# A change to a kernel

A Trainium2 kernel in raw Bass. Each change is traced through the code before it is run; then its result is given, and at the end why.

## The inputs

From the reference program:

~~~python
kernel_name = 'mk_seq_postln_d2_jaxref_r8_4fcd9f'
~~~

The reference program's inputs, by name, type and shape:

~~~text
L0_attn_x: float32 [4, 512, 128]
L0_attn_W_qkv: float32 [384, 128]
L0_attn_W_out: float32 [128, 128]
L0_ffn_shared_w1: float32 [512, 128]
L0_ffn_shared_w2: float32 [128, 512]
L0_ffn_experts_w1: float32 [8, 512, 128]
L0_ffn_experts_w2: float32 [8, 128, 512]
L0_ffn_gate_w: float32 [8, 128]
L1_attn_norm_w: float32 [128]
L1_attn_W_in: float32 [128, 512]
L1_attn_conv_w: float32 [256, 1, 4]
L1_attn_W_x: float32 [256, 96]
L1_attn_W_dt: float32 [64, 256]
L1_attn_b_dt: float32 [256]
L1_attn_A_log: float32 [256, 16]
L1_attn_D_param: float32 [256]
L1_attn_W_out: float32 [256, 128]
L1_ffn_w_router: float32 [128, 8]
L1_ffn_w_gate: float32 [8, 128, 512]
L1_ffn_w_up: float32 [8, 128, 512]
L1_ffn_w_down: float32 [8, 512, 128]
L1_ffn_ws_gate: float32 [128, 512]
L1_ffn_ws_up: float32 [128, 512]
L1_ffn_ws_down: float32 [512, 128]
~~~

## The kernel

This version passes the check below. Parts that the changes do not touch are left out, as marked.

~~~python
import numpy as np
import concourse.bass as bass
from concourse import mybir
from contextlib import ExitStack, contextmanager
F32 = mybir.dt.float32
BF16 = mybir.dt.bfloat16
I32 = mybir.dt.int32
U32 = mybir.dt.uint32
ALU = mybir.AluOpType
ACT = mybir.ActivationFunctionType
AXX = mybir.AxisListType.X
ds = bass.ds
P = 128
D = 128
NB = 4
S = 512
QT = S // P
T = NB * S
NT = T // P
NE = 8
HID = 512
HB = HID // P
ROUTED = (2 * T + NE * (P - 1)) // P
SLOTS = NT + ROUTED
ROWS = SLOTS * P
EI = 256
EH = EI // P
NS = 16
KC = 4
DTR = 64
BC = 2 * NS
LN_EPS = 1e-5
RMS_EPS = 1e-6
SCALE = float(D) ** -0.5
NEVER = -3.0e38
class Steps:
    def __init__(self, eng, sem):
        self.eng, self.sem, self.n = eng, sem, 0
    def mark(self, ins):
        ins.then_inc(self.sem, 1)
        self.n = self.n + 1
    def link(self, ins):
        self.mark(ins)
        self.eng.wait_ge(self.sem, self.n)
    @contextmanager
    def loop(self, lo, hi, per):
        base = self.n
        with self.eng.Fori(0, hi - lo) as i:
            self.n = base + i * per
            yield i + lo
        self.n = base + (hi - lo) * per
class Share:
    def __init__(self, sem, base):
        self.sem, self.base = sem, base
    def at(self, n):
        return self.sem, n + self.base
def build(nc, a, out):
    ctx = ExitStack()
    with ctx:
        def sb(name, shape, dt=F32):
            return ctx.enter_context(nc.sbuf_tensor(name, shape, dt))
        def sem(name):
            return ctx.enter_context(nc.semaphore(name))
        xs = nc.dram_tensor("xs", (ROWS, D), F32).ap()
        ys = nc.dram_tensor("ys", (ROWS, D), F32).ap()
        x_all = sb("x_all", [P, T])
        ident = sb("ident", [P, P])
        ones = sb("ones", [P, P])
        before = sb("before", [P, P])
# ... lines 70 to 99 left out
        logits = sb("logits", [P, NT, NE])
        rank8 = sb("rank8", [P, NE]); rank8i = sb("rank8i", [P, NE], I32)
        slot_row = sb("slot_row", [P, ROUTED]); slot_rowi = sb("slot_rowi", [P, ROUTED], I32)
        eq = sb("eq", [P, NT, NE]); sc = sb("sc", [P, NT, NE]); l2 = sb("l2", [P, NT, NE])
        oh = [sb(f"oh{k}", [P, NT, NE]) for k in range(2)]
        mm = [sb(f"mm{k}", [P, NT]) for k in range(2)]
        ms = [sb(f"ms{k}", [P, NT]) for k in range(2)]
        mask = sb("mask", [P, NT, NE])
        gap = sb("gap", [P, NT]); egap = sb("egap", [P, NT]); den = sb("den", [P, NT]); zsum = sb("zsum", [P, NT])
        gates = [sb(f"gates{k}", [P, NT]) for k in range(2)]
        carry = sb("carry", [P, NE, NT])
        tot = sb("tot", [P, NE, NT]); incl = sb("incl", [P, NE, NT])
        cnt_i = sb("cnt_i", [P, NE], I32); cnt = sb("cnt", [P, NE]); ends = sb("ends", [P, NE]); offs = sb("offs", [P, NE])
        pos = sb("pos", [P, NT, NE]); posk = sb("posk", [P, NT, NE]); posf = [sb(f"posf{k}", [P, NT]) for k in range(2)]
        rows = [sb(f"rows{k}", [P, NT], U32) for k in range(2)]
        past = sb("past", [P, ROUTED, NE]); slot_ef = sb("slot_ef", [P, ROUTED])
        slot_e = sb("slot_e", [P, SLOTS], I32)
# ... lines 117 to 122 left out
        def area(at, *shape):
            n = int(np.prod(shape))
            v = work[:, at:at + n]
            if len(shape) == 2:
                v = v.rearrange("p (a b) -> p a b", a=shape[0])
            return v
# ... lines 129 to 154 left out
        ps = ctx.enter_context(nc.psum_tensor("ps", [P, 8, 512], F32))
        def bank(k, n=512):
            return ps[:, k, 0:n]
        def tile_of(ap, t):
            return ap[:, ds(t * D, D)]
        def tiles(ap):
            return ap.rearrange("p (q d) -> p q d", d=D)
        def layers(name, per_layer):
            s = sem(name)
            return [Share(s, l * per_layer) for l in range(2)]
        def fills(k):
            return (SLOTS - k + 3) // 4
# ... lines 167 to 175 left out
        stats_set = layers("stats_set", NB); rstd_set = layers("rstd_set", NB)
        normed_set = layers("normed_set", NB); kept = layers("kept", NB)
        xs_stored = layers("xs_stored", 16 * NB)
        nT_ps = layers("nT_ps", NB); nT_set = layers("nT_set", NB)
        logit_ps = layers("logit_ps", NB); logits_set = layers("logits_set", NB)
        mask_set = layers("mask_set", 1); count_ps = layers("count_ps", 1)
        gap_set = layers("gap_set", 1); egap_set = layers("egap_set", 1)
        rows_set = layers("rows_set", 1); scattered = layers("scattered", 16 * 2 * NT)
        xin_loaded_ = [layers(f"xin_loaded{k}", 16 * fills(k)) for k in range(4)]
        xin_loaded = [[r[l] for r in xin_loaded_] for l in range(2)]
        x_ps = layers("x_ps", SLOTS); xT_set = layers("xT_set", SLOTS)
        h_ps = layers("h_ps", SLOTS); th_set = layers("th_set", SLOTS)
        hs_set = layers("hs_set", SLOTS); hT_ps = layers("hT_ps", SLOTS)
        hT_set = layers("hT_set", SLOTS); y_ps = layers("y_ps", SLOTS)
# ... lines 190 to 203 left out
        parts_set = sem("parts_set"); dl_ps = sem("dl_ps"); soft_abs = sem("soft_abs"); soft_exp = sem("soft_exp")
        soft_ln = sem("soft_ln"); soft_fix = sem("soft_fix"); du_set = sem("du_set"); delta_set = sem("delta_set")
        b_ps = sem("b_ps"); c_ps = sem("c_ps"); dA_set = sem("dA_set"); cc_set = sem("cc_set")
        dbu_set = sem("dbu_set"); st_set = sem("st_set"); hc_set = sem("hc_set"); y_sum = sem("y_sum")
        yg_set = sem("yg_set"); o_ps = sem("o_ps"); o_added = sem("o_added")
        block = ctx.enter_context(nc.Block())
        LOOP_LO, LOOP_TRIPS = 1, (SLOTS - 3) // 4
        def slot_steps(loop, step):
            for i in range(-2, LOOP_LO):
                step(0, i)
            with loop as m:
                for k in range(4):
                    step(m, LOOP_LO + k)
            for i in range(LOOP_LO + 4 * LOOP_TRIPS, SLOTS + 1):
                step(0, i)
        def valid(i, n=SLOTS):
            return not isinstance(i, int) or 0 <= i < n
        def wait_pos(eng, s, value):
            if isinstance(value, int) and value <= 0:
                return
            eng.wait_ge(*s.at(value))
        @block.sync
        def _(sp):
            def load_seq(b):
                if not isinstance(b, int):
                    sp.wait_ge(xbT_ps, b)
                sp.dma_start(xb, a["x"][ds(b * S, S), :].rearrange("(q p) d -> p q d", p=P)).then_inc(xb_loaded, 16)
            def load_weights(done, *pairs):
                for dst, name in pairs:
                    sp.dma_start(dst[:], a[name]).then_inc(done, 16)
            load_seq(0)
            load_weights(ld_att, (wq, "wq"), (wk, "wk"), (wv, "wv"), (woT, "woT"))
            load_weights(ld_gate, (gate[0], "gate0"), (gate[1], "gate1"))
            sp.dma_start(x_all[:].rearrange("p (t d) -> p t d", d=D),
                         a["x"].rearrange("(t p) d -> p t d", p=P)).then_inc(ld_x, 16)
            with sp.Fori(1, NB) as b:
                load_seq(b)
            load_weights(ld_ss, (norm_w, "norm_w"), (w_in, "w_in"), (conv, "conv"), (w_dtl, "w_dtl"), (w_bc3, "w_bc3"),
                         (w_dt, "w_dt"), (b_dt, "b_dt"), (a_log, "a_log"), (d_par, "d_par"), (w_out, "w_out"))
            def moe(l):
                with sp.Fori(0, NB) as b:
                    sp.wait_ge(*normed_set[l].at(b + 1))
                    sp.dma_start(xs[ds(b * S, S), :].rearrange("(q p) d -> p q d", p=P),
                                 normed[:, :, :]).then_inc(xs_stored[l].sem, 16)
                sp.wait_ge(*xs_stored[l].at(16 * NB))
                def load(i, k):
                    if not isinstance(i, int) or i >= 4:
                        sp.wait_ge(*x_ps[l].at(i - 3))
                    sp.dma_start(xin[k % 4][:, :], xs[ds(i * P, P), :]).then_inc(xin_loaded[l][k % 4].sem, 16)
                for i in range(4):
                    load(i, i)
                with sp.Fori(0, (NT - 4) // 4) as m:
                    for k in range(4):
                        load(m * 4 + (k + 4), k)
                sp.wait_ge(*scattered[l].at(16 * 2 * NT))
                trips = ROUTED // 4
                with sp.Fori(0, trips) as m:
                    for k in range(4):
                        load(m * 4 + (NT + k), k)
                for i in range(NT + 4 * trips, SLOTS):
                    load(i, i)
                if l == 0:
                    load_weights(ld_f1, (wg, "wg"), (wu, "wu"), (wd, "wd"))
                for k in range(4):
                    sp.wait_ge(*ys_stored[l][k].at(16 * fills(k)))
                sp.dma_start(tiles(shared), ys[0:T, :].rearrange("(t p) d -> p t d", p=P)).then_inc(shared_loaded[l].sem, 16)
            moe(0)
            moe(1)
            with sp.Fori(0, NB) as b:
                sp.wait_ge(*layer_out[1].at(b + 1))
                sp.dma_start(out[ds(b * S, S), :].rearrange("(q p) d -> p q d", p=P),
                             tiles(x_all[:, ds(b * S, S)])).then_inc(out_stored, 16)
            sp.wait_ge(out_stored, 16 * NB)
        @block.tensor
        def _(pe):
            mm_ = nc.tensor.matmul
            tr = nc.tensor.transpose
            pe.wait_ge(ld_att, 64)
            mm_(bank(5, P), wq[:, :], wk[:, :], start=True, stop=True).then_inc(w_ps, 1)
            mm_(bank(6, P), wv[:, :], woT[:, :], start=True, stop=True).then_inc(w_ps, 1)
            pe.wait_ge(consts, 4)
            pe.wait_ge(w_set, 2)
            def project(b):
                pe.wait_ge(xb_loaded, b * 16 + 16)
                for q in range(QT):
                    last = tr(ps[:, 6, q * P:(q + 1) * P], xb[:, q, :], ident[:, :])
                last.then_inc(xbT_ps, 1)
                pe.wait_ge(xbT_set, b + 1)
                mm_(bank(5), wqk[:, :], xbT, start=True, stop=True).then_inc(qm_ps, 1)
                for q in range(QT):
                    last = mm_(ps[:, 6, q * P:(q + 1) * P], xbT[:, q * P:(q + 1) * P], wvo[:, :], start=True, stop=True)
                last.then_inc(v_ps, 1)
            def router(l, b):
                pe.wait_ge(*normed_set[l].at(b + 1))
                for q in range(QT):
                    last = tr(ps[:, 5, q * P:(q + 1) * P], normed[:, q, :], ident[:, :])
                last.then_inc(nT_ps[l].sem, 1)
                pe.wait_ge(*nT_set[l].at(b + 1))
                for q in range(QT):
                    last = mm_(ps[:, 6, q * NE:(q + 1) * NE], normT[:, q * P:(q + 1) * P], gate[l][:, :],
                               start=True, stop=True)
                last.then_inc(logit_ps[l].sem, 1)
                pe.wait_ge(*logits_set[l].at(b + 1))
            def attend(b, first, final):
                pe.wait_ge(qmT_set, b + 1)
                for q in range(QT):
                    mm_(bank(q), qmT[:, q * P:(q + 1) * P], xbT, start=True, stop=True).then_inc(scores_ps, 1)
                pe.wait_ge(v_set, b + 1)
                if not final:
                    project(b + 1)
                def turn(q):
                    pe.wait_ge(probs_set, b * QT + (q + 1))
                    if q > 0 or not first:
                        pe.wait_ge(pT_set, b * QT + q)
                    for k in range(QT):
                        last = tr(ps[:, 7, k * P:(k + 1) * P], probs[:, q, k * P:(k + 1) * P], ident[:, :])
                    last.then_inc(pT_ps, 1)
                def context(q):
                    pe.wait_ge(pT_set, b * QT + (q + 1))
                    if q == 0 and not first:
                        pe.wait_ge(ctx_added, b)
                    for k in range(QT):
                        last = mm_(ps[:, 4, q * P:(q + 1) * P], pT[q % 2][:, k * P:(k + 1) * P],
                                   tile_of(v_all, b * QT + k), start=(k == 0), stop=(k == QT - 1))
                    last.then_inc(ctx_ps, 1)
                turn(0)
                for q in range(QT):
                    if q + 1 < QT:
                        turn(q + 1)
                    context(q)
                if not first:
                    router(0, b - 1)
            project(0)
            attend(0, True, False)
            pe.wait_ge(ld_gate, 32)
            with pe.Fori(1, NB - 1) as b:
                attend(b, False, False)
            attend(NB - 1, False, True)
            router(0, NB - 1)
            def moe(l):
                pe.wait_ge(*mask_set[l].at(1))
                flat = mask[:, :, :].rearrange("p t e -> p (t e)")
                mm_(bank(2, NT * NE), before[:, :], flat, start=True, stop=True)
                mm_(bank(3, NT * NE), ones[:, :], flat, start=True, stop=True).then_inc(count_ps[l].sem, 1)
                pe.wait_ge(*rows_set[l].at(1))
                wa, wb, wc = ((w1, None, w2), (wg, wu, wd))[l]
                hbank = (4, 6)
                pe.wait_ge(*((ld_f0, 32), (ld_f1, 48))[l])
                expert = {}
                def expert_of(i, k):
                    if isinstance(i, int):
                        expert.clear()
                        if i < NT:
                            return NE * HID
                        return pe.value_load(slot_e[0:1, i:i + 1], min_val=0, max_val=NE * HID)
                    if k not in expert:
                        expert[k] = pe.value_load(slot_e[0:1, ds(i, 1)], min_val=0, max_val=NE * HID)
                    return expert[k]
                def step(m, k):
                    i = m * 4 + k
                    x, h, t, y = i + 2, i + 1, i, i - 1
                    if valid(x):
                        q = (k + 2) % 4
                        pe.wait_ge(*xin_loaded[l][q].at((m + (k + 2) // 4 + 1) * 16))
                        wait_pos(pe, xT_set[l], x)
                        tr(bank(0, P), xin[q][:, :], ident[:, :]).then_inc(x_ps[l].sem, 1)
                    if valid(h):
                        p = (k + 1) % 2
                        e = expert_of(h, k + 1)
                        pe.wait_ge(*xT_set[l].at(h + 1))
                        wait_pos(pe, hs_set[l], h - 1)
                        last = mm_(bank(hbank[0] + p), xT[p][:, :], wa[:, ds(e, HID)], start=True, stop=True)
                        if wb is not None:
                            last = mm_(bank(hbank[1] + p), xT[p][:, :], wb[:, ds(e, HID)], start=True, stop=True)
                        last.then_inc(h_ps[l].sem, 1)
                        if not isinstance(h, int) and k < 3:
                            expert_of(h + 1, k + 2)
                    if valid(t):
                        p = k % 2
                        pe.wait_ge(*hs_set[l].at(t + 1))
                        wait_pos(pe, hT_set[l], t - 1)
                        for j in range(HB):
                            last = tr(ps[:, 2 + p, j * P:(j + 1) * P], hs[p][:, j * P:(j + 1) * P], ident[:, :])
                        last.then_inc(hT_ps[l].sem, 1)
                    if valid(y):
                        p = (k - 1) % 2
                        e = expert_of(y, k - 1)
                        pe.wait_ge(*hT_set[l].at(y + 1))
                        wait_pos(pe, yout_set[l], y)
                        for j in range(HB):
                            last = mm_(bank(1, D), hT[p][:, j * P:(j + 1) * P], wc[:, ds(e + j * D, D)],
                                       start=(j == 0), stop=(j == HB - 1))
                        last.then_inc(y_ps[l].sem, 1)
                slot_steps(pe.Fori(0, LOOP_TRIPS), step)
# ... lines 398 to 401 left out
            def ss(b, first):
# ... lines 403 to 407 left out
                for h in range(EH):
                    mm_(bank(1 + h), w_in[:, h * P:(h + 1) * P], xnT, start=True, stop=True).then_inc(xi_ps, 1)
                for h in range(EH):
                    mm_(bank(3 + h), w_in[:, EI + h * P:EI + (h + 1) * P], xnT, start=True, stop=True).then_inc(z_ps, 1)
                for h in range(EH):
                    pe.wait_ge(xi_set, b * EH + (h + 1))
# ... lines 414 to 430 left out
                def spread(n, j, p, free):
                    if free:
                        pe.wait_ge(dbu_set, n - 1)
                    mm_(bank(p), sel[:, ds(j * P, P)], parts[:, :], start=True, stop=True).then_inc(b_ps, 1)
                    if free:
                        pe.wait_ge(cc_set, n - 1)
                    mm_(bank(2 + p), sel[:, ds((j + NS) * P, P)], parts[:, :], start=True, stop=True).then_inc(c_ps, 1)
                def add_up(n, p, start, stop):
                    pe.wait_ge(hc_set, n + 1)
                    for h in range(EH):
                        last = mm_(bank(6 + h), ident[:, :], hc[p][:, h, :], start=start, stop=stop)
                    last.then_inc(y_sum, 1)
                def pair(m, spreads, adds, start, stop):
                    for p in range(2):
                        if spreads:
                            spread(b * NS + m * 2 + p, m * 2 + p, p, not (first and isinstance(m, int) and m == 0))
                    for p in range(2):
                        if adds:
                            add_up(b * NS + m * 2 + (p - 2), p, start and p == 0, stop and p == 1)
# ... lines 450 to 467 left out
        def _(act):
            A = nc.scalar.activation
            steps = Steps(act, act_step)
            def cp(dst, src, **kw):
                return A(dst, src, ACT.Copy, **kw)
            act.wait_ge(w_ps, 1)
# ... lines 474 to 476 left out
            def project(b):
                act.wait_ge(xbT_ps, b + 1)
                cp(xbT, bank(6)).then_inc(xbT_set, 1)
            def values(b):
                act.wait_ge(v_ps, b + 1)
                cp(v_all[:, ds(b * S, S)], bank(6)).then_inc(v_set, 1)
            def router(l, b):
                act.wait_ge(*nT_ps[l].at(b + 1))
                cp(normT[:, :], bank(5)).then_inc(nT_set[l].sem, 1)
            def attend(b, first, final):
                def soften(q):
                    act.wait_ge(nmax_set, b * QT + (q + 1))
                    A(probs[:, q, :], bank(q), ACT.Exp, bias=nmx[:, q:q + 1], scale=SCALE,
                      accum_out=rs[:, q:q + 1]).then_inc(probs_set, 1)
                for q in range(QT - 1):
                    soften(q)
                if not final:
                    project(b + 1)
                soften(QT - 1)
                if not final:
                    values(b + 1)
                for q in range(QT):
                    act.wait_ge(pT_ps, b * QT + (q + 1))
                    cp(pT[q % 2], bank(7)).then_inc(pT_set, 1)
                if not first:
                    router(0, b - 1)
# ... lines 503 to 506 left out
            with act.Fori(1, NB - 1) as b:
                attend(b, False, False)
            act.dma_start(w2[:], a["w2"]).then_inc(ld_f0, 16)
            attend(NB - 1, False, True)
            router(0, NB - 1)
            def moe(l):
                act.wait_ge(*gap_set[l].at(1))
                A(egap[:, :], gap[:, :], ACT.Exp).then_inc(egap_set[l].sem, 1)
                if l:
                    act.wait_ge(*gap_set[l].at(2))
                    A(sc[:, :, :], l2[:, :, :], ACT.Exp).then_inc(egap_set[l].sem, 1)
                def step(m, k):
                    i = m * 4 + k
                    h, t, y = i + 1, i, i - 1
                    if valid(h):
                        p = (k + 1) % 2
                        act.wait_ge(*h_ps[l].at(h + 1))
                        wait_pos(act, hs_set[l], h - 1)
                        A(th[p], bank(4 + p), ACT.Tanh, scale=0.5).then_inc(th_set[l].sem, 1)
                    if valid(t):
                        p = k % 2
                        act.wait_ge(*hT_ps[l].at(t + 1))
                        wait_pos(act, y_ps[l], t - 1)
                        cp(hT[p], bank(2 + p)).then_inc(hT_set[l].sem, 1)
                    if valid(y):
                        q = (k - 1) % 4
                        act.wait_ge(*y_ps[l].at(y + 1))
                        wait_pos(act, ys_stored[l][q], (m + (k - 1) // 4) * 16)
                        A(yout[q][:, :], bank(1, D), ACT.Copy, scale=0.5).then_inc(yout_set[l].sem, 1)
                        act.wait_ge(*yout_set[l].at(y + 1))
                        act.dma_start(ys[ds(y * P, P), :], yout[q][:, :]).then_inc(ys_stored[l][q].sem, 16)
                slot_steps(act.Fori(0, LOOP_TRIPS), step)
                with act.Fori(0, NB) as b:
                    act.wait_ge(*var_set[l].at(b + 1))
                    A(srt, mv[:, :, 1], ACT.Sqrt).then_inc(std_set[l].sem, 1)
            moe(0)
            act.wait_ge(ld_ss, 160)
            A(a_neg[:, :], a_log[:, :], ACT.Exp).then_inc(a_set, 1)
            def ss(b):
                act.wait_ge(*layer_out[0].at(NB))
# ... lines 547 to 562 left out
                act.wait_ge(bc_ps, b + 1)
                cp(hi[:, :], ps[0:3 * BC, 5, :]).then_inc(hi_set, 1)
                act.wait_ge(dtl_ps, b + 1)
                cp(dts[0:DTR, :], ps[0:DTR, 0, :]).then_inc(dts_set, 1)
                act.wait_ge(dl_ps, b + 1)
                act.wait_ge(xa_set, b * EH + EH)
# ... lines 569 to 574 left out
                act.wait_ge(act_step, steps.n)
                A(u2, u1, ACT.Exp, scale=-1.0).then_inc(soft_exp, 1)
                act.wait_ge(soft_exp, b + 1)
                A(u1, u2, ACT.Ln, bias=1.0).then_inc(soft_ln, 1)
                act.wait_ge(delta_set, b + 1)
                def state(n, j, p, fresh):
                    if not fresh:
                        act.wait_ge(st_set, n - 1)
                    for h in range(EH):
                        lo = 1 if h else 0
                        last = A(dA[p][:, h, lo:S], delta[:, h, lo:S], ACT.Exp, scale=a_neg[:, ds(j + h * NS, 1)])
                    last.then_inc(dA_set, 1)
                    act.wait_ge(c_ps, n + 1)
                    if not fresh:
                        act.wait_ge(hc_set, n - 1)
                    cp(cc[p], bank(2 + p)).then_inc(cc_set, 1)
# ... lines 591 to 602 left out
        def _(dve):
            V = nc.vector
            steps = Steps(dve, dve_step)
            link = steps.link
            def take_qm(b):
                dve.wait_ge(qm_ps, b + 1)
                V.tensor_copy(qmT, bank(5)).then_inc(qmT_set, 1)
            def take_logits(l, b):
                dve.wait_ge(*logit_ps[l].at(b + 1))
                V.tensor_copy(logits[:].rearrange("p t e -> p (t e)")[:, ds(b * QT * NE, QT * NE)],
                              ps[:, 6, 0:QT * NE]).then_inc(logits_set[l].sem, 1)
            def norm_stats(done):
                for q in range(QT):
                    steps.mark(V.bn_stats(stats[:, q, :], pre[:, q, :]))
                dve.wait_ge(dve_step, steps.n)
                V.tensor_copy(stats_n[:, :], stats[:, :, 0])
                for q in range(QT - 1):
                    V.bn_aggr(mv[:, q, :], stats[:, q, :])
                done(V.bn_aggr(mv[:, QT - 1, :], stats[:, QT - 1, :]))
            NORM_STEPS = QT
            COMBINE_STEPS = 3 * QT - 1 + NORM_STEPS + 2
            def norm_apply(l, b):
                dve.wait_ge(*rstd_set[l].at(b + 1))
                for q in range(QT):
                    last = V.tensor_scalar(normed[:, q, :], pre[:, q, :], mv[:, q, 0:1], rstd[:, q:q + 1],
                                           ALU.subtract, ALU.mult)
                last.then_inc(normed_set[l].sem, 1)
            def reuse(l, b):
                dve.wait_ge(*xs_stored[l].at(b * 16 + 16))
                dve.wait_ge(*kept[l].at(b + 1))
            def attend_norm(b):
                dve.wait_ge(ctx_ps, b * QT + QT)
                for q in range(QT):
                    last = V.scalar_tensor_tensor(out=pre[:, q, :], in0=ps[:, 4, q * P:(q + 1) * P],
                                                  scalar=rinv[:, q:q + 1], in1=tile_of(x_all, b * QT + q),
                                                  op0=ALU.mult, op1=ALU.add)
                last.then_inc(ctx_added, 1)
                dve.wait_ge(ctx_added, b + 1)
                norm_stats(lambda ins: ins.then_inc(stats_set[0].sem, 1))
                norm_apply(0, b)
            ATT_NORM = NORM_STEPS
            def attend(b, first, final):
                for q in range(QT):
                    dve.wait_ge(scores_ps, b * QT + (q + 1))
                    link(V.reduce_max(mx[:, q:q + 1], bank(q), AXX))
                    V.tensor_scalar(nmx[:, q:q + 1], mx[:, q:q + 1], -SCALE, None, ALU.mult).then_inc(nmax_set, 1)
                if not final:
                    take_qm(b + 1)
                if not first:
                    attend_norm(b - 1)
                    take_logits(0, b - 1)
                    reuse(0, b - 1)
                dve.wait_ge(probs_set, b * QT + QT)
                link(V.reciprocal(rinv, rs))
# ... lines 657 to 671 left out
            def moe(l):
                tok_exp = [P, NT, NE]
                def over_e(ap):
                    return ap.unsqueeze(2).to_broadcast(tok_exp)
                def over_t(ap):
                    return ap.unsqueeze(1).to_broadcast(tok_exp)
                dve.wait_ge(*logits_set[l].at(NB))
                src = logits
                for k in range(2):
                    link(V.reduce_max(mm[k][:, :], src[:, :, :], AXX))
                    link(V.tensor_tensor(eq[:, :, :], src[:, :, :], over_e(mm[k][:, :]), ALU.is_equal))
                    link(V.tensor_tensor(sc[:, :, :], eq[:, :, :], over_t(rank8[:, :]), ALU.mult))
                    link(V.reduce_max(ms[k][:, :], sc[:, :, :], AXX))
                    link(V.tensor_tensor(oh[k][:, :, :], sc[:, :, :], over_e(ms[k][:, :]), ALU.is_equal))
                    if k == 0:
                        link(V.scalar_tensor_tensor(out=l2[:, :, :].rearrange("p t e -> p (t e)"),
                                                    in0=oh[0][:, :, :].rearrange("p t e -> p (t e)"), scalar=NEVER,
                                                    in1=logits[:, :, :].rearrange("p t e -> p (t e)"),
                                                    op0=ALU.mult, op1=ALU.add))
                        src = l2
                V.tensor_tensor(mask[:, :, :], oh[0][:, :, :], oh[1][:, :, :], ALU.add).then_inc(mask_set[l].sem, 1)
                V.tensor_tensor(gap[:, :], mm[1][:, :], mm[0][:, :], ALU.subtract).then_inc(gap_set[l].sem, 1)
                if l:
                    V.tensor_tensor(l2[:, :, :], logits[:, :, :], over_e(mm[0][:, :]), ALU.subtract).then_inc(gap_set[l].sem, 1)
                dve.wait_ge(*count_ps[l].at(1))
                link(V.tensor_copy(tot[:, :, :], ps[:, 3, 0:NT * NE].rearrange("p (t e) -> p e t", e=NE)))
                flat = "p e t -> p (e t)"
                link(V.tensor_tensor_scan(incl[:, :, :].rearrange(flat), carry[:, :, :].rearrange(flat),
                                          tot[:, :, :].rearrange(flat), 0.0, ALU.mult, ALU.add))
                link(V.tensor_scalar(cnt_i[:, :], incl[:, :, NT - 1], float(P - 1), None, ALU.add))
                link(V.tensor_scalar(cnt_i[:, :], cnt_i[:, :], 7, None, ALU.arith_shift_right))
                link(V.tensor_scalar(cnt[:, :], cnt_i[:, :], float(P), None, ALU.mult))
                link(V.tensor_tensor_scan(ends[:, :], ones[:, 0:NE], cnt[:, :], float(T), ALU.mult, ALU.add))
                link(V.tensor_tensor(offs[:, :], ends[:, :], cnt[:, :], ALU.subtract))
                link(V.tensor_tensor(incl[:, :, :], incl[:, :, :], tot[:, :, :], ALU.subtract))
                link(V.tensor_tensor(pos[:, :, :], incl[:, :, :].rearrange("p e t -> p t e"),
                                     ps[:, 2, 0:NT * NE].rearrange("p (t e) -> p t e", e=NE), ALU.add))
                link(V.tensor_tensor(pos[:, :, :], pos[:, :, :], over_t(offs[:, :]), ALU.add))
                for k in range(2):
                    link(V.tensor_tensor(posk[:, :, :], pos[:, :, :], oh[k][:, :, :], ALU.mult))
                    link(V.reduce_sum(posf[k][:, :], posk[:, :, :], AXX))
                    link(V.tensor_copy(rows[k][:, :], posf[k][:, :]))
                shp = [P, ROUTED, NE]
                link(V.tensor_tensor(past[:, :, :], slot_row[:, :].unsqueeze(2).to_broadcast(shp),
                                     ends[:, :].unsqueeze(1).to_broadcast(shp), ALU.is_ge))
                link(V.reduce_sum(slot_ef[:, :], past[:, :, :], AXX))
                V.tensor_scalar(slot_e[:, NT:SLOTS], slot_ef[:, :], float(NE - 1), float(HID), ALU.min, ALU.mult).then_inc(rows_set[l].sem, 1)
                dve.wait_ge(*egap_set[l].at(1))
                if l:
                    dve.wait_ge(*egap_set[l].at(2))
                    link(V.reduce_sum(zsum[:, :], sc[:, :, :], AXX))
                    link(V.tensor_scalar(zsum[:, :], zsum[:, :], 1e-8, 1.0, ALU.mult, ALU.add))
                    link(V.tensor_tensor(den[:, :], zsum[:, :], egap[:, :], ALU.add))
                else:
                    link(V.tensor_scalar(den[:, :], egap[:, :], 1.0, None, ALU.add))
                link(V.reciprocal(gates[0][:, :], den[:, :]))
                link(V.tensor_tensor(gates[1][:, :], gates[0][:, :], egap[:, :], ALU.mult))
                def step(m, k):
                    i = m * 4 + k
                    x, h = i + 2, i + 1
                    if valid(x):
                        p = k % 2
                        dve.wait_ge(*x_ps[l].at(x + 1))
                        wait_pos(dve, h_ps[l], x - 1)
                        V.tensor_copy(xT[p][:, :], bank(0, P)).then_inc(xT_set[l].sem, 1)
                    if valid(h):
                        p = (k + 1) % 2
                        dve.wait_ge(*th_set[l].at(h + 1))
                        wait_pos(dve, hT_ps[l], h - 1)
                        if l:
                            link(V.scalar_tensor_tensor(out=ga[p], in0=th[p], scalar=1.0, in1=bank(4 + p),
                                                        op0=ALU.add, op1=ALU.mult))
                            V.tensor_tensor(hs[p], ga[p], bank(6 + p), ALU.mult).then_inc(hs_set[l].sem, 1)
                        else:
                            V.scalar_tensor_tensor(out=hs[p], in0=th[p], scalar=1.0, in1=bank(4 + p),
                                                   op0=ALU.add, op1=ALU.mult).then_inc(hs_set[l].sem, 1)
                slot_steps(steps.loop(0, LOOP_TRIPS, 4 * l), step)
                dve.wait_ge(*shared_loaded[l].at(16))
                with steps.loop(0, NB // 2, 2 * COMBINE_STEPS) as m:
                    for g in range(2):
# ... lines 752 to 765 left out
                        norm_stats(link)
                        V.tensor_scalar(mv[:, :, 1], mv[:, :, 1], LN_EPS, None, ALU.add).then_inc(var_set[l].sem, 1)
                        dve.wait_ge(*std_set[l].at(b + 1))
                        link(V.reciprocal(rstd[:, :], srt))
# ... lines 770 to 781 left out
            def ss(b, first):
# ... lines 783 to 786 left out
                for h in range(EH):
                    dve.wait_ge(z_th, b * EH + (h + 1))
                    V.scalar_tensor_tensor(out=zs[:, h, :], in0=u2[:, h, :], scalar=1.0, in1=bank(3 + h),
                                           op0=ALU.add, op1=ALU.mult).then_inc(zs_set, 1)
                for h in range(EH):
                    dve.wait_ge(conv_th, b * EH + (h + 1))
                    V.scalar_tensor_tensor(out=xa[:, h, :], in0=u1[:, h, :], scalar=1.0, in1=bank(1 + h),
                                           op0=ALU.add, op1=ALU.mult).then_inc(xa_set, 1)
                dve.wait_ge(hi_set, b + 1)
                r = res[0:3 * BC, :]
# ... lines 797 to 842 left out
            SS_STEPS = 4 + 1 + 1 + EH + NORM_STEPS
# ... lines 844 to 848 left out
        def _(pool):
            G = nc.gpsimd
# ... lines 851 to 872 left out
            def diagonals():
                pool.wait_ge(ld_ss, 160)
                link(G.tensor_scalar(conv[:, :, :], conv[:, :, :], 0.5, None, ALU.mult))
                for h in range(EH):
                    for k in range(KC):
                        G.tensor_scalar(diag[:, h * KC + k, :], ident[:, :], conv[:, h, k:k + 1], None, ALU.mult)\
                            .then_inc(diag_set, 1)
            def norm(l):
                def one(b):
                    if l:
                        ss(b)
                    pool.wait_ge(*stats_set[l].at(b + 1))
                    link(G.tensor_tensor(mv[:, :, 1], mv[:, :, 1], eps[:, 0, :], ALU.add))
                    G.tensor_tensor(rstd[:, :], mv[:, :, 1], half[:, :], ALU.pow).then_inc(rstd_set[l].sem, 1)
                    pool.wait_ge(*normed_set[l].at(b + 1))
                    G.tensor_copy(x_all[:, ds(b * S, S)], normed[:].rearrange("p q d -> p (q d)")).then_inc(kept[l].sem, 1)
# ... lines 889 to 903 left out
                def weigh(n, p, fresh):
                    pool.wait_ge(st_set, n + 1)
                    pool.wait_ge(cc_set, n + 1)
                    if not fresh:
                        pool.wait_ge(y_sum, n - 1)
                    G.tensor_tensor(hc[p], st[p],
                                    cc[p].unsqueeze(1).to_broadcast([P, EH, S]), ALU.mult).then_inc(hc_set, 1)
# ... lines 911 to 915 left out
            def moe(l):
                pool.wait_ge(*rows_set[l].at(1))
                pool.wait_ge(*kept[l].at(NB))
                pool.wait_ge(xs_zeroed, 16)
                for t in range(NT):
                    for k in range(2):
                        G.indirect_dma_start(out=xs, out_offset=bass.IndirectOffsetOnAxis(ap=rows[k][:, t:t + 1], axis=0),
                                             in_=x_all[:, t * D:(t + 1) * D], in_offset=None).then_inc(scattered[l].sem, 16)
                if l == 0:
                    diagonals()
                for k in range(4):
                    pool.wait_ge(*ys_stored[l][k].at(16 * fills(k)))
                for t in range(NT):
                    if t >= 8:
                        pool.wait_ge(*combined[l].at(t // 4 - 1))
                    for k in range(2):
                        G.indirect_dma_start(out=y_k[k][t % 8], out_offset=None, in_=ys,
                                             in_offset=bass.IndirectOffsetOnAxis(ap=rows[k][:, t:t + 1], axis=0))\
                            .then_inc(gathered[l][t % 8].sem, 16)
# ... lines 935 to 938 left out
def kernel(**inputs):
# ... lines 940 to 970 left out
    args = {k: nc.dram_tensor(f"in_{k}", v.shape, mybir.dt.from_np(v.dtype), kind="ExternalInput").ap()
            for k, v in put.items()}
    out = nc.dram_tensor("out", (T, D), F32, kind="ExternalOutput").ap()
# ... lines 974 to 977 left out
~~~

## The check

Each version is built for the chip and then run in the instruction-level simulator with its race detector on. The run must end, and the outputs must be finite and agree with the reference within bounds. A version can fail by a data race, a semaphore race, a deadlock, NaN or inf, wrong values, a read of memory that it has not written, or a refusal by the build. The simulator fills memory that was never written with NaN and refuses most reads of bytes that still belong to an earlier tile. The race detector takes semaphore waits and drains, with what follows from them, as order. Queue order serves between TensorE's matmuls and transposes, except in the row-tile case below; on another engine it does not order a compute instruction's write after an earlier compute instruction's read, whatever the distance. It also counts as data races, when nothing orders them, two engines on one PSUM bank and 32-partition quadrant, reads included; two matmuls from different row tiles of one tiling mode into one bank and quadrant; and two Pool instructions in which different Q7 cores both read or both write the same 16 partitions, the cores being counted from each operand's start partition. A wait on an engine's compute instruction covers its earlier compute instructions. Most reads of SBUF or PSUM bytes last written under another tensor's name are refused, padding included.

## Change 1, to the kernel above

~~~diff
--- before.py
+++ after.py
@@ -179,6 +179,7 @@
         nT_ps = layers("nT_ps", NB); nT_set = layers("nT_set", NB)
         logit_ps = layers("logit_ps", NB); logits_set = layers("logits_set", NB)
         mask_set = layers("mask_set", 1); count_ps = layers("count_ps", 1)
+        counts_taken = layers("counts_taken", 1)
         gap_set = layers("gap_set", 1); egap_set = layers("egap_set", 1)
         rows_set = layers("rows_set", 1); scattered = layers("scattered", 16 * 2 * NT)
         xin_loaded_ = [layers(f"xin_loaded{k}", 16 * fills(k)) for k in range(4)]
@@ -207,7 +208,9 @@
         dbu_set = sem("dbu_set"); st_set = sem("st_set"); hc_set = sem("hc_set"); y_sum = sem("y_sum")
         yg_set = sem("yg_set"); o_ps = sem("o_ps"); o_added = sem("o_added")
         block = ctx.enter_context(nc.Block())
-        LOOP_LO, LOOP_TRIPS = 1, (SLOTS - 3) // 4
+        LOOP_LO = 9
+        LOOP_TRIPS = (SLOTS - 2 - LOOP_LO) // 4
+        COUNT_STEP, EGAP_STEP = 1, 2
         def slot_steps(loop, step):
             for i in range(-2, LOOP_LO):
                 step(0, i)
@@ -216,6 +219,7 @@
                     step(m, LOOP_LO + k)
             for i in range(LOOP_LO + 4 * LOOP_TRIPS, SLOTS + 1):
                 step(0, i)
+        before_ps, tiles_ps = (ps[:, 0, P + k * NT * NE:P + (k + 1) * NT * NE] for k in range(2))
         def valid(i, n=SLOTS):
             return not isinstance(i, int) or 0 <= i < n
         def wait_pos(eng, s, value):
@@ -241,17 +245,21 @@
             load_weights(ld_ss, (norm_w, "norm_w"), (w_in, "w_in"), (conv, "conv"), (w_dtl, "w_dtl"), (w_bc3, "w_bc3"),
                          (w_dt, "w_dt"), (b_dt, "b_dt"), (a_log, "a_log"), (d_par, "d_par"), (w_out, "w_out"))
             def moe(l):
-                with sp.Fori(0, NB) as b:
+                def keep_rows(b):
                     sp.wait_ge(*normed_set[l].at(b + 1))
                     sp.dma_start(xs[ds(b * S, S), :].rearrange("(q p) d -> p q d", p=P),
                                  normed[:, :, :]).then_inc(xs_stored[l].sem, 16)
-                sp.wait_ge(*xs_stored[l].at(16 * NB))
                 def load(i, k):
                     if not isinstance(i, int) or i >= 4:
                         sp.wait_ge(*x_ps[l].at(i - 3))
                     sp.dma_start(xin[k % 4][:, :], xs[ds(i * P, P), :]).then_inc(xin_loaded[l][k % 4].sem, 16)
+                with sp.Fori(0, NB - 1) as b:
+                    keep_rows(b)
+                sp.wait_ge(*xs_stored[l].at(16 * (NB - 1)))
                 for i in range(4):
                     load(i, i)
+                keep_rows(NB - 1)
+                sp.wait_ge(*xs_stored[l].at(16 * NB))
                 with sp.Fori(0, (NT - 4) // 4) as m:
                     for k in range(4):
                         load(m * 4 + (k + 4), k)
@@ -341,14 +349,16 @@
             attend(NB - 1, False, True)
             router(0, NB - 1)
             def moe(l):
-                pe.wait_ge(*mask_set[l].at(1))
-                flat = mask[:, :, :].rearrange("p t e -> p (t e)")
-                mm_(bank(2, NT * NE), before[:, :], flat, start=True, stop=True)
-                mm_(bank(3, NT * NE), ones[:, :], flat, start=True, stop=True).then_inc(count_ps[l].sem, 1)
-                pe.wait_ge(*rows_set[l].at(1))
                 wa, wb, wc = ((w1, None, w2), (wg, wu, wd))[l]
                 hbank = (4, 6)
                 pe.wait_ge(*((ld_f0, 32), (ld_f1, 48))[l])
+                def counts():
+                    pe.wait_ge(*mask_set[l].at(1))
+                    pe.wait_ge(*xT_set[l].at(COUNT_STEP + 2))
+                    flat = mask[:, :, :].rearrange("p t e -> p (t e)")
+                    mm_(before_ps, before[:, :], flat, start=True, stop=True)
+                    mm_(tiles_ps, ones[:, :], flat, start=True, stop=True).then_inc(count_ps[l].sem, 1)
+                    pe.wait_ge(*counts_taken[l].at(1))
                 expert = {}
                 def expert_of(i, k):
                     if isinstance(i, int):
@@ -362,6 +372,10 @@
                 def step(m, k):
                     i = m * 4 + k
                     x, h, t, y = i + 2, i + 1, i, i - 1
+                    if isinstance(m, int) and i == COUNT_STEP:
+                        counts()
+                    if isinstance(m, int) and i == LOOP_LO - 1:
+                        pe.wait_ge(*rows_set[l].at(2))
                     if valid(x):
                         q = (k + 2) % 4
                         pe.wait_ge(*xin_loaded[l][q].at((m + (k + 2) // 4 + 1) * 16))
@@ -376,7 +390,7 @@
                         if wb is not None:
                             last = mm_(bank(hbank[1] + p), xT[p][:, :], wb[:, ds(e, HID)], start=True, stop=True)
                         last.then_inc(h_ps[l].sem, 1)
-                        if not isinstance(h, int) and k < 3:
+                        if not isinstance(h, int) and k < LOOP_LO + 3:
                             expert_of(h + 1, k + 2)
                     if valid(t):
                         p = k % 2
@@ -510,14 +524,17 @@
             attend(NB - 1, False, True)
             router(0, NB - 1)
             def moe(l):
-                act.wait_ge(*gap_set[l].at(1))
-                A(egap[:, :], gap[:, :], ACT.Exp).then_inc(egap_set[l].sem, 1)
-                if l:
-                    act.wait_ge(*gap_set[l].at(2))
-                    A(sc[:, :, :], l2[:, :, :], ACT.Exp).then_inc(egap_set[l].sem, 1)
+                def exp_gaps():
+                    act.wait_ge(*gap_set[l].at(1))
+                    A(egap[:, :], gap[:, :], ACT.Exp).then_inc(egap_set[l].sem, 1)
+                    if l:
+                        act.wait_ge(*gap_set[l].at(2))
+                        A(sc[:, :, :], l2[:, :, :], ACT.Exp).then_inc(egap_set[l].sem, 1)
                 def step(m, k):
                     i = m * 4 + k
                     h, t, y = i + 1, i, i - 1
+                    if isinstance(m, int) and i == EGAP_STEP:
+                        exp_gaps()
                     if valid(h):
                         p = (k + 1) % 2
                         act.wait_ge(*h_ps[l].at(h + 1))
@@ -675,60 +692,79 @@
                     return ap.unsqueeze(2).to_broadcast(tok_exp)
                 def over_t(ap):
                     return ap.unsqueeze(1).to_broadcast(tok_exp)
-                dve.wait_ge(*logits_set[l].at(NB))
-                src = logits
-                for k in range(2):
-                    link(V.reduce_max(mm[k][:, :], src[:, :, :], AXX))
-                    link(V.tensor_tensor(eq[:, :, :], src[:, :, :], over_e(mm[k][:, :]), ALU.is_equal))
-                    link(V.tensor_tensor(sc[:, :, :], eq[:, :, :], over_t(rank8[:, :]), ALU.mult))
-                    link(V.reduce_max(ms[k][:, :], sc[:, :, :], AXX))
-                    link(V.tensor_tensor(oh[k][:, :, :], sc[:, :, :], over_e(ms[k][:, :]), ALU.is_equal))
-                    if k == 0:
-                        link(V.scalar_tensor_tensor(out=l2[:, :, :].rearrange("p t e -> p (t e)"),
-                                                    in0=oh[0][:, :, :].rearrange("p t e -> p (t e)"), scalar=NEVER,
-                                                    in1=logits[:, :, :].rearrange("p t e -> p (t e)"),
-                                                    op0=ALU.mult, op1=ALU.add))
-                        src = l2
-                V.tensor_tensor(mask[:, :, :], oh[0][:, :, :], oh[1][:, :, :], ALU.add).then_inc(mask_set[l].sem, 1)
-                V.tensor_tensor(gap[:, :], mm[1][:, :], mm[0][:, :], ALU.subtract).then_inc(gap_set[l].sem, 1)
-                if l:
-                    V.tensor_tensor(l2[:, :, :], logits[:, :, :], over_e(mm[0][:, :]), ALU.subtract).then_inc(gap_set[l].sem, 1)
-                dve.wait_ge(*count_ps[l].at(1))
-                link(V.tensor_copy(tot[:, :, :], ps[:, 3, 0:NT * NE].rearrange("p (t e) -> p e t", e=NE)))
-                flat = "p e t -> p (e t)"
-                link(V.tensor_tensor_scan(incl[:, :, :].rearrange(flat), carry[:, :, :].rearrange(flat),
-                                          tot[:, :, :].rearrange(flat), 0.0, ALU.mult, ALU.add))
-                link(V.tensor_scalar(cnt_i[:, :], incl[:, :, NT - 1], float(P - 1), None, ALU.add))
-                link(V.tensor_scalar(cnt_i[:, :], cnt_i[:, :], 7, None, ALU.arith_shift_right))
-                link(V.tensor_scalar(cnt[:, :], cnt_i[:, :], float(P), None, ALU.mult))
-                link(V.tensor_tensor_scan(ends[:, :], ones[:, 0:NE], cnt[:, :], float(T), ALU.mult, ALU.add))
-                link(V.tensor_tensor(offs[:, :], ends[:, :], cnt[:, :], ALU.subtract))
-                link(V.tensor_tensor(incl[:, :, :], incl[:, :, :], tot[:, :, :], ALU.subtract))
-                link(V.tensor_tensor(pos[:, :, :], incl[:, :, :].rearrange("p e t -> p t e"),
-                                     ps[:, 2, 0:NT * NE].rearrange("p (t e) -> p t e", e=NE), ALU.add))
-                link(V.tensor_tensor(pos[:, :, :], pos[:, :, :], over_t(offs[:, :]), ALU.add))
-                for k in range(2):
-                    link(V.tensor_tensor(posk[:, :, :], pos[:, :, :], oh[k][:, :, :], ALU.mult))
-                    link(V.reduce_sum(posf[k][:, :], posk[:, :, :], AXX))
-                    link(V.tensor_copy(rows[k][:, :], posf[k][:, :]))
-                shp = [P, ROUTED, NE]
-                link(V.tensor_tensor(past[:, :, :], slot_row[:, :].unsqueeze(2).to_broadcast(shp),
-                                     ends[:, :].unsqueeze(1).to_broadcast(shp), ALU.is_ge))
-                link(V.reduce_sum(slot_ef[:, :], past[:, :, :], AXX))
-                V.tensor_scalar(slot_e[:, NT:SLOTS], slot_ef[:, :], float(NE - 1), float(HID), ALU.min, ALU.mult).then_inc(rows_set[l].sem, 1)
-                dve.wait_ge(*egap_set[l].at(1))
-                if l:
-                    dve.wait_ge(*egap_set[l].at(2))
-                    link(V.reduce_sum(zsum[:, :], sc[:, :, :], AXX))
-                    link(V.tensor_scalar(zsum[:, :], zsum[:, :], 1e-8, 1.0, ALU.mult, ALU.add))
-                    link(V.tensor_tensor(den[:, :], zsum[:, :], egap[:, :], ALU.add))
-                else:
-                    link(V.tensor_scalar(den[:, :], egap[:, :], 1.0, None, ALU.add))
-                link(V.reciprocal(gates[0][:, :], den[:, :]))
-                link(V.tensor_tensor(gates[1][:, :], gates[0][:, :], egap[:, :], ALU.mult))
+                def routing():
+                    dve.wait_ge(*logits_set[l].at(NB))
+                    src = logits
+                    for k in range(2):
+                        link(V.reduce_max(mm[k][:, :], src[:, :, :], AXX))
+                        link(V.tensor_tensor(eq[:, :, :], src[:, :, :], over_e(mm[k][:, :]), ALU.is_equal))
+                        link(V.tensor_tensor(sc[:, :, :], eq[:, :, :], over_t(rank8[:, :]), ALU.mult))
+                        link(V.reduce_max(ms[k][:, :], sc[:, :, :], AXX))
+                        link(V.tensor_tensor(oh[k][:, :, :], sc[:, :, :], over_e(ms[k][:, :]), ALU.is_equal))
+                        if k == 0:
+                            link(V.scalar_tensor_tensor(out=l2[:, :, :].rearrange("p t e -> p (t e)"),
+                                                        in0=oh[0][:, :, :].rearrange("p t e -> p (t e)"), scalar=NEVER,
+                                                        in1=logits[:, :, :].rearrange("p t e -> p (t e)"),
+                                                        op0=ALU.mult, op1=ALU.add))
+                            src = l2
+                        yield
+                    V.tensor_tensor(mask[:, :, :], oh[0][:, :, :], oh[1][:, :, :], ALU.add).then_inc(mask_set[l].sem, 1)
+                    V.tensor_tensor(gap[:, :], mm[1][:, :], mm[0][:, :], ALU.subtract).then_inc(gap_set[l].sem, 1)
+                    if l:
+                        V.tensor_tensor(l2[:, :, :], logits[:, :, :], over_e(mm[0][:, :]),
+                                        ALU.subtract).then_inc(gap_set[l].sem, 1)
+                    yield
+                    dve.wait_ge(*count_ps[l].at(1))
+                    link(V.tensor_copy(tot[:, :, :], tiles_ps.rearrange("p (t e) -> p e t", e=NE)))
+                    V.tensor_copy(pos[:, :, :].rearrange("p t e -> p (t e)"), before_ps).then_inc(counts_taken[l].sem, 1)
+                    yield
+                    dve.wait_ge(*counts_taken[l].at(1))
+                    flat = "p e t -> p (e t)"
+                    link(V.tensor_tensor_scan(incl[:, :, :].rearrange(flat), carry[:, :, :].rearrange(flat),
+                                              tot[:, :, :].rearrange(flat), 0.0, ALU.mult, ALU.add))
+                    link(V.tensor_scalar(cnt_i[:, :], incl[:, :, NT - 1], float(P - 1), None, ALU.add))
+                    link(V.tensor_scalar(cnt_i[:, :], cnt_i[:, :], 7, None, ALU.arith_shift_right))
+                    yield
+                    link(V.tensor_scalar(cnt[:, :], cnt_i[:, :], float(P), None, ALU.mult))
+                    link(V.tensor_tensor_scan(ends[:, :], ones[:, 0:NE], cnt[:, :], float(T), ALU.mult, ALU.add))
+                    link(V.tensor_tensor(offs[:, :], ends[:, :], cnt[:, :], ALU.subtract))
+                    link(V.tensor_tensor(incl[:, :, :], incl[:, :, :], tot[:, :, :], ALU.subtract))
+                    link(V.tensor_tensor(pos[:, :, :], incl[:, :, :].rearrange("p e t -> p t e"),
+                                         pos[:, :, :], ALU.add))
+                    yield
+                    link(V.tensor_tensor(pos[:, :, :], pos[:, :, :], over_t(offs[:, :]), ALU.add))
+                    for k in range(2):
+                        link(V.tensor_tensor(posk[:, :, :], pos[:, :, :], oh[k][:, :, :], ALU.mult))
+                        link(V.reduce_sum(posf[k][:, :], posk[:, :, :], AXX))
+                        last = V.tensor_copy(rows[k][:, :], posf[k][:, :])
+                        if k == 0:
+                            link(last)
+                    last.then_inc(rows_set[l].sem, 1)
+                    yield
+                    shp = [P, ROUTED, NE]
+                    link(V.tensor_tensor(past[:, :, :], slot_row[:, :].unsqueeze(2).to_broadcast(shp),
+                                         ends[:, :].unsqueeze(1).to_broadcast(shp), ALU.is_ge))
+                    link(V.reduce_sum(slot_ef[:, :], past[:, :, :], AXX))
+                    V.tensor_scalar(slot_e[:, NT:SLOTS], slot_ef[:, :], float(NE - 1), float(HID),
+                                    ALU.min, ALU.mult).then_inc(rows_set[l].sem, 1)
+                    yield
+                    dve.wait_ge(*egap_set[l].at(1))
+                    if l:
+                        dve.wait_ge(*egap_set[l].at(2))
+                        link(V.reduce_sum(zsum[:, :], sc[:, :, :], AXX))
+                        link(V.tensor_scalar(zsum[:, :], zsum[:, :], 1e-8, 1.0, ALU.mult, ALU.add))
+                        link(V.tensor_tensor(den[:, :], zsum[:, :], egap[:, :], ALU.add))
+                    else:
+                        link(V.tensor_scalar(den[:, :], egap[:, :], 1.0, None, ALU.add))
+                    link(V.reciprocal(gates[0][:, :], den[:, :]))
+                    link(V.tensor_tensor(gates[1][:, :], gates[0][:, :], egap[:, :], ALU.mult))
+                    yield
+                route = routing()
                 def step(m, k):
                     i = m * 4 + k
                     x, h = i + 2, i + 1
+                    if isinstance(m, int):
+                        next(route, None)
                     if valid(x):
                         p = k % 2
                         dve.wait_ge(*x_ps[l].at(x + 1))
~~~

### Trace

1. The diff, in order.
   - Semaphores: new `counts_taken`, incremented once per layer. `rows_set = layers("rows_set", 1)` stays as context.
   - `LOOP_LO` goes from 1 to 9, and `LOOP_TRIPS` to (SLOTS-2-9)//4.
   - `before_ps` and `tiles_ps` are views of bank 0.
   - SP: four `xin` loads are issued before the last `keep_rows`.
   - PE: the count matmuls move to step 1 and into bank 0, a `rows_set` wait at(2) is added at step 8, and the prefetch bound becomes `k < LOOP_LO + 3`.
   - ACT: the gap exponentials move to step 2.
   - DVE: routing becomes a generator, one piece per static step. `pos` is first filled from PSUM, and `rows_set` is incremented after `rows` and again after `slot_e`.
   - Pool: no hunk.

2. Loop numbers. T=2048, NT=16, ROUTED=5112//128=39, SLOTS=55. Static steps are -2..8, LOOP_TRIPS=44//4=11, the loop covers i=9..52, and the tail is 53..55. The largest x in the loop is 54, below 55. Trip 0 has k=9..12. Expert keys are 10..13 for h, of which 11..13 are prefetched by k=9,10,11, and 8 and 9 for the first two y. With k=9 and m=0 the `xin` wait is (0+11//4+1)*16=48, and x=11 is the third fill of buffer 3, so it agrees. Parities follow i because the loop stride is 4. `steps.loop` still counts 4 links a trip in layer 1, and the prologue links are counted one by one. Sound.

3. Bank 0. NT*NE=128, so `before_ps` is columns 128..255 and `tiles_ps` 256..383, inside the 512 of the bank. Does a count matmul meet DVE's read of bank 0? PE waits `xT_set` at 3, so x=0,1,2 are copied out, and x=3 is transposed only after `counts_taken`. That increment sits on the `before_ps` copy, after the linked `tot` copy. No accumulation group is open in bank 0, so the start flags clear nothing needed (the Trainium skill's PSUM page: `first_mm` clears bits over the whole bank, not data). Closed by the two waits.

4. Does step 1 hang? DVE pieces run thus: -2 first expert, -1 second expert, 0 mask and gap, 1 counts, 2 scan, 3 offsets, 4 `rows`, 5 `slot_e`, 6 gates. PE at step 1 needs the mask and x=2 from DVE step 0. DVE step 0 ends on `th_set` 2, which comes from ACT step 0 on PE's h=1 at PE step 0. All of these precede PE's counts. DVE step 1 then gets `count_ps`. ACT step 2 needs gap from DVE step 0, and DVE step 6 needs egap from ACT step 2. SP's loads 4..15 need no scatter. No cycle.

5. SP's early loads. `xs_stored` ≥ 48 is reached only by all three stores, because the fourth is not issued yet. Slots 0..3 are rows 0..511, stored by b=0. Then the fourth store is issued and 64 is waited for. The DRAM order is sound. Whether `xin` shares bytes with attention buffers lies in lines left out.

6. The removed early waits on PE. The first transposes and h matmuls use banks 0, 4, 5. PE passed `probs_set` for every q in `attend(NB - 1, ...)`, and `router` ends in a wait on `logits_set`, which follows DVE's reads of bank 4 and ACT's `nT_set` for bank 5. In layer 0 these cover the new first writes. The matching lines of layer 1 are partly left out.

7. New operands. `before_ps` and `tiles_ps` are fp32 PSUM reads by DVE into SBUF, one PSUM input each, which is legal. `pos` is written by the copy, and DVE waits on `counts_taken` before using it, so the same-engine read is ordered. `incl` + `pos` in place has the same start and size, with the prior copy waited for. The second `rows` copy is not linked, but its increment is on `rows_set`, and the readers are on Pool.

8. `rows_set` values. `layers("rows_set", 1)` gives Share bases 0 and 1. Layer 0 now increments twice: 1 after `rows`, 2 after `slot_e`. In layer 0 Pool waits `at(1)` = 1 and PE `at(2)` = 2, both right. In layer 1 the increments bring 3 after `rows` and 4 after `slot_e`. Pool's `pool.wait_ge(*rows_set[l].at(1))` is 1+1=2, already reached in layer 0. PE's `at(2)` is 3, reached by `rows`, not `slot_e`.

9. Is PE's weak wait harmful? At step 7, PE's h=8 requires `xT_set[1]` at 9, that is x=8, copied by DVE at step 6. That copy follows the `slot_e` write of step 5 on the same engine, and a wait on a DVE instruction covers its earlier ones. The first `value_load` comes in the loop at i=9. The read of `slot_e` is ordered by that other path.

10. Is Pool's weak wait covered likewise? The next lines are `pool.wait_ge(*kept[l].at(NB))`, incremented by Pool itself after `normed_set` for the last batch, and `xs_zeroed`, reached long before. `normed_set` comes from `norm_apply`, ahead of the layer's routing; the logits of the last batch still have to be taken after it. The scatter then reads `ap=rows[k][:, t:t + 1]` for t=0..15. DVE writes `rows[0]` and `rows[1]` in piece 4 of layer 1, with no wait on `scattered` and none on Pool after `kept`. Nothing puts the layer-1 write before or after the DMA's index read. In time the scatter starts as soon as `kept` reaches 4 for the layer, while DVE still has two argmax pieces, the counts and the scans to run. The index reads therefore take layer 0's rows, and DVE later overwrites bytes whose reads are not ordered with that write. Followed to failure.

11. The other counters. `gap_set` and `egap_set` are incremented twice only in layer 1, the last one, so base 1 with values 2 and 3 fits. `counts_taken` and `mask_set` are incremented once a layer and fit. Only `rows_set` is incremented twice in layer 0 with a base step of 1.

12. Weighing. Layer 0 traces clean. In layer 1 the Pool scatter is unordered with DVE's writes of `rows` on every schedule, since its wait value 2 is already spent. Stale rows would also misplace tokens and give wrong values, but that shows only at the end, while the race detector meets the unordered accesses to `rows0`/`rows1` first. One engine makes all the increments in order, so this is not a semaphore race, and no wait is out of reach. The forecast is a data race in the second layer.

Verdict before the run: it fails with a data race (chance of passing: 3 in 100).

### Result

The version failed with a data race.

~~~text
RaceCondition: Single-core race (core 0)
WRITE(xs) without proper synchronization with prior op WRITE(xs) that updates scattered to 544, but this WRITE only waited on scattered >= 512. Both are SDMA packets (numbered per (queue, engine) ring, over the whole run, in the order their producers registered them): prior is packet #66 on SWDGE queue 0 (qPoolDynamic) engine 10; current is packet #93 on SWDGE queue 0 (qPoolDynamic) engine 0: different SDMA engines of one queue, and nothing but a waited semaphore orders packets across engines. Remedy: wait the earlier DMA's semaphore before issuing the later one, or keep every packet of one de [cut]
Prior Instruction I-4951 :  PL DMACopy out=[dt.float32@xs_set:[[128, 7040], [1, 128]]] in=[dt.float32@x_all_set:[[2048, 128], [1, 128]], dt.uint32@rows1_set:[[16, 128], [1, 1]], R[Pool_last_index_4949]] queue=qPoolDynamic mode=Copy oob_is_err=True cce_op=AluOpType.bypass single_packet=False ant_dge_precooked=False  update:S[scattered]+=16
Current Instruction I-5032 :  PL DMACopy out=[dt.float32@xs_set:[[128, 7040], [1, 128]]] in=[dt.float32@x_all_set+1792:[[2048, 128], [1, 128]], dt.uint32@rows0_set+14:[[16, 128], [1, 1]], R[Pool_last_index_5030]] queue=qPoolDynamic mode=Copy oob_is_err=True cce_op=AluOpType.bypass single_packet=False ant_dge_precooked=False  update:S[scattered]+=16
~~~

## Trying a fix

Steps 8 and 10 found it: Pool's layer-1 `rows_set` wait, 2, is already spent. The message shows its consequence: `scattered` 544 (512+32) marks t=0's `rows1` scatter, stale; offset 1792 marks t=14's `rows0`, rewritten. Mixed routings hit one `xs` row. The message is cut. The layer base must be 2.

~~~diff
--- before.py
+++ after.py
@@ -182,5 +182,5 @@
         counts_taken = layers("counts_taken", 1)
         gap_set = layers("gap_set", 1); egap_set = layers("egap_set", 1)
-        rows_set = layers("rows_set", 1); scattered = layers("scattered", 16 * 2 * NT)
+        rows_set = layers("rows_set", 2); scattered = layers("scattered", 16 * 2 * NT)
         xin_loaded_ = [layers(f"xin_loaded{k}", 16 * fills(k)) for k in range(4)]
         xin_loaded = [[r[l] for r in xin_loaded_] for l in range(2)]
~~~

In layer 1 Pool now waits for 3, set after `rows`, and PE for 4, set after `slot_e`; layer 0 keeps 1 and 2. All scatters then use one routing, whose rows are distinct. DVE reaches both increments without the layer-1 scatter, so no cycle arises. The failing run passed layer 0 and the early layer-1 steps, which supports the other moves. Left-out buffer sharing and the layer-1 tail remain the risk. Chance of passing: 92 in 100.

The patched version passed the check.

The pass confirms that bases 0 and 2 let layer 1 wait for its own routing; the patch cures the fault, adds no surplus order and keeps every move of the change. That the `rows1` scatter read stale indices and the `rows0` scatter rewritten ones is the try's inference, since the message prints no index values. The left-out buffer sharing and the layer-1 tail, named as risks, raised no fault; the patched version was not run on a chip.

## Why change 1 failed

A layer-1 wait through `layers(name, per_layer)` counts layer 1's own increments only if `per_layer` equals the total that layer 0 adds, as `Share.at` adds that fixed base to each wait of layer 1. Before the change `rows_set` had one increment a layer, after `slot_e` and so after both `rows` writes.

A chip would be exposed to the same harm: the spent wait orders nothing, so tokens can go to stale or colliding rows. No chip was run.

The trace in hindsight. The forecast of a data race in the second layer was right, and steps 8 and 10 decided it: the wait is spent, and no other path covers Pool.

Step 12 is false in "the race detector meets the unordered accesses to `rows0`/`rows1` first": the reported pair is two writes of `xs`. Step 10's "The index reads therefore take layer 0's rows" is likely too broad. Layer 0's rows alone are distinct, so the overlap points to a mixture of two routings.

PE's wait of 3, from steps 8 and 9, becomes 4 in the patched version, so it no longer rests on the other path. The pass also supports steps 3 to 5 under the checker. Step 6 rested partly on left-out lines, as it said. Its list of banks 0, 4 and 5 is too short for layer 1, where the h matmuls with `wb` also write banks 6 and 7.

To carry over. When a change alters how much a layer adds to a semaphore that the layers share, recount the per-layer base as well as each wait value, and test every wait of a later layer against the total that the earlier ones leave behind.
